# A change to a kernel

A Trainium2 kernel in Tile for eight cores. Each change is traced through the code before it is run; then its result is given, and at the end why.

## The inputs

From the reference program:

~~~python
kernel_name = 'mk_xattn_ffn_d1_seqx_r4_301bf4'
~~~

The reference program's inputs, by name, type and shape, before any split over the cores:

~~~text
x: bfloat16 [4, 512, 512]
ctx_1024: bfloat16 [4, 512, 256]
L0_xattn_Wq: bfloat16 [128, 256]
L0_xattn_bq: bfloat16 [128]
L0_xattn_Wk: bfloat16 [128, 256]
L0_xattn_bk: bfloat16 [128]
L0_ffn_gate_w: bfloat16 [512, 1536]
L0_ffn_up_w: bfloat16 [512, 1536]
L0_ffn_down_w: bfloat16 [1536, 512]
L0_ffn_gate_scale: bfloat16 [1536]
L0_ffn_up_scale: bfloat16 [1536]
L0_ffn_down_scale: bfloat16 [512]
~~~

## The kernel

This version passes the check below.

~~~python
from concourse import mybir
from concourse.libnrt import (
    TRN2_NUM_CORES_PER_NODE,
    PhysicalAddress,
    get_dma_mask_from_physical,
    logical_to_physical_core_id,
)
from concourse.masks import make_identity
BF = mybir.dt.bfloat16
F32 = mybir.dt.float32
U16 = mybir.dt.uint16
ALU = mybir.AluOpType
ACTF = mybir.ActivationFunctionType
AX = mybir.AxisListType
ET = mybir.EngineType
GROUPS = [list(range(8))]
NODE = TRN2_NUM_CORES_PER_NODE
PIECES = [(0, 0, 256), (0, 256, 256), (1, 0, 256), (1, 256, 256)]
def route_to_rank0(arm):
    rank = arm.logical % 8
    phys0 = logical_to_physical_core_id(arm.logical - rank, arm.node_id_4, trn_type="TRN2")
    return rank, PhysicalAddress.from_phys(phys0), get_dma_mask_from_physical(arm.pa.phys, phys0)
def input_shard_spec():
    ab = ("core_a", "core_b")
    return {
        "x": (ab, "hbm", None),
        "ctx_1024": (ab, None, None),
        "L0_ffn_gate_w": (ab, "hbm"),
        "L0_ffn_up_w": (ab, "hbm"),
        "L0_ffn_down_w": (ab, "hbm"),
        "L0_ffn_down_scale": ("hbm",),
    }
def kernel(tc, ins, outs):
    nc = tc.nc
    out = outs[0]
    x_d, ctx_d = ins["x"], ins["ctx_1024"]
    gw_d, uw_d, dw_d = ins["L0_ffn_gate_w"], ins["L0_ffn_up_w"], ins["L0_ffn_down_w"]
    v, a, g, pe = nc.vector, nc.scalar, nc.gpsimd, nc.tensor
    with tc.sbuf_pool(name="sb", bufs=1) as sb, tc.psum_pool(name="ps", bufs=1) as ps, tc.manual_schedule(
        engines={ET.PE, ET.DVE, ET.Activation, ET.Pool, ET.SP}
    ):
        def S(shape, dt, name):
            return sb.tile(shape, dt, name=name)
        def P(shape, dt, tag, bufs):
            return ps.tile(shape, dt, tag=tag, bufs=bufs, name="ps_" + tag)
        ctx_sb = S([128, 4, 256], BF, "ctx_sb")
        wqk_sb = S([128, 2, 256], BF, "wqk_sb")
        bqk = S([1, 2, 128], BF, "bqk")
        ones = S([1, 1], BF, "ones")
        rows = S([24, 128], BF, "rows")
        x_sb = S([128, 2, 512], BF, "x_sb")
        gw = S([128, 768], BF, "gw")
        uw = S([128, 768], BF, "uw")
        dw = S([128, 3, 256], BF, "dw")
        dsc = S([128, 256], BF, "dsc")
        ident = S([128, 128], BF, "ident")
        mhalf = S([128, 1], F32, "mhalf")
        warm = S([128, 512], BF, "warm")
        onesb = S([128, 128], BF, "onesb")
        avg = S([128, 128], BF, "avg")
        one32 = S([1, 1], F32, "one32")
        order = [(0, 0), (1, 0), (0, 1), (1, 1), (0, 2), (1, 2), (2, 0), (2, 1), (2, 2)]
        mine = [[S([128, 256], BF, f"m{w}{c}") for c in range(3)] for w in range(3)]
        allw = [[S([128, 8, 256], BF, f"aw{w}{c}") for c in range(3)] for w in range(3)]
        oall = [S([128, 7, n], BF, f"oa{q}") for q, (_, _, n) in enumerate(PIECES)]
        ob = [S([128, n], BF, f"ob{q}") for q, (_, _, n) in enumerate(PIECES)]
        cc_cm = tc.collective(
            replica_groups=GROUPS,
            sems=9 + len(PIECES),
            shared_outs=[allw[w][c][:] for w, c in order] + [o[:] for o in oall],
        )
        cc = cc_cm.__enter__()
        inc = [0]
        def send(i, dst, src):
            inc[0] = cc.remote_dma_broadcast_einops(dst[:], src[:], remote_sem=cc.sems[i], repeat="R p f -> S p R f")
        def send_w(i):
            w, c = order[i]
            send(i, allw[w][c], mine[w][c])
        ctx_v = ctx_d[0].rearrange("(k p) c -> p k c", p=128)
        rowv = lambda name: ins[name].rearrange("(o d) -> o d", o=1)
        nc.sync.dma_start(out=ctx_sb[:, 0:2, :], in_=ctx_v[:, 0:2, :])
        nc.sync.dma_start(out=wqk_sb[:, 1, :], in_=ins["L0_xattn_Wk"][:, :])
        nc.sync.dma_start(out=ctx_sb[:, 2:4, :], in_=ctx_v[:, 2:4, :])
        nc.sync.dma_start(out=wqk_sb[:, 0, :], in_=ins["L0_xattn_Wq"][:, :])
        nc.sync.dma_start(out=bqk[:, 0, :], in_=rowv("L0_xattn_bq"))
        nc.sync.dma_start(out=gw[:, 0:256], in_=gw_d[:, 0:256])
        for j in range(2):
            nc.sync.dma_start(out=x_sb[:, j, :], in_=x_d[0, j * 128:(j + 1) * 128, :])
        nc.sync.dma_start(out=uw[:, 0:256], in_=uw_d[:, 0:256])
        nc.sync.dma_start(out=gw[:, 256:768], in_=gw_d[:, 256:768])
        nc.sync.dma_start(out=uw[:, 256:768], in_=uw_d[:, 256:768])
        nc.sync.dma_start(out=dw[:], in_=dw_d.rearrange("(k p) c -> p k c", p=128))
        v.memset(warm[:], 0.0)
        v.memset(ones[:], 1.0)
        make_identity(nc, ident[:])
        g.dma_start(out=bqk[:, 1, :], in_=rowv("L0_xattn_bk"))
        g.memset(onesb[:], 1.0)
        g.memset(avg[:], 2.0 ** -9)
        g.memset(one32[:], 1.0)
        g.memset(mhalf[:], -0.5)
        nc.sync.dma_start(out=rows[0:12, :], in_=ins["L0_ffn_gate_scale"].rearrange("(o d) -> o d", d=128))
        nc.sync.dma_start(out=rows[12:24, :], in_=ins["L0_ffn_up_scale"].rearrange("(o d) -> o d", d=128))
        nc.sync.dma_start(
            out=dsc[:], in_=ins["L0_ffn_down_scale"].rearrange("(o d) -> o d", o=1).broadcast_to([128, 256])
        )
        edum = S([1, 1], F32, "edum")
        a.activation(out=edum[:], in_=warm[0:1, 0:1], func=ACTF.Exp)
        def warmup(n, cols=128, tag="x", bufs=4):
            wps = P([128, 512], F32, tag, bufs)
            for _ in range(n):
                pe.matmul(wps[:, 0:cols], lhsT=warm[:, 0:128], rhs=warm[:, 0:cols], start=True, stop=True)
        warmup(4, 512, "i", 5)
        ex = [[S([128, 256], BF, f"ex{w}{c}") for c in range(3)] for w in range(3)]
        def piece(w, c):
            return dw[:, c, :] if w == 2 else (gw, uw)[w][:, c * 256:(c + 1) * 256]
        def quant_mask(w, c):
            v.tensor_scalar(
                out=ex[w][c][:].bitcast(U16), in0=piece(w, c).bitcast(U16), scalar1=0x7F80, scalar2=None,
                op0=ALU.bitwise_and,
            )
        def quant_scale(w, c):
            v.tensor_scalar(out=ex[w][c][:], in0=ex[w][c][:], scalar1=2.0 ** -6, scalar2=24.0, op0=ALU.max, op1=ALU.mult)
        def quant_round(w, c):
            t = sb.tile([128, 256], BF, tag="qt", bufs=3, name="qt")
            g.tensor_tensor(out=t[:], in0=piece(w, c), in1=ex[w][c][:], op=ALU.add)
            g.tensor_tensor(out=mine[w][c][:], in0=t[:], in1=ex[w][c][:], op=ALU.subtract)
            if w < 2:
                send_w(order.index((w, c)))
        st1 = S([128, 2, 6], F32, "st1")
        mv1 = S([128, 2, 2], F32, "mv1")
        ve1 = S([128, 2], F32, "ve1")
        rs1 = S([128, 2], F32, "rs1")
        mhalf2 = S([128, 2], F32, "mhalf2")
        g.memset(mhalf2[:], -0.5)
        ctxT = S([128, 2, 512], BF, "ctxT")
        wT = S([128, 2, 2, 128], BF, "wT")
        qkT = S([128, 2, 512], BF, "qkT")
        bqf = S([128, 2], F32, "bqf")
        copy = lambda eng: v.tensor_copy if eng == 0 else a.copy
        def ctx_T(h, eng):
            p = P([128, 2, 256], BF, "y", 2)
            for nk in range(2):
                for ck in range(2):
                    pe.transpose(p[:, ck, nk * 128:(nk + 1) * 128], ctx_sb[:, 2 * h + nk, ck * 128:(ck + 1) * 128], ident[:])
            copy(eng)(out=ctxT[:, :, h * 256:(h + 1) * 256], in_=p[:])
        def w_T(w, eng):
            p = P([128, 2, 128], BF, "i", 5)
            for ck in range(2):
                pe.transpose(p[:, ck, :], wqk_sb[:, w, ck * 128:(ck + 1) * 128], ident[:])
            copy(eng)(out=wT[:, w, :, :], in_=p[:])
        def proj(w, h):
            p = P([128, 256], F32, "i", 5)
            for ck in range(2):
                pe.matmul(p[:], lhsT=wT[:, w, ck, :], rhs=ctxT[:, ck, h * 256:(h + 1) * 256], start=ck == 0, stop=ck == 1)
            return p
        def proj_ev(p, w, h, eng):
            o = qkT[:, w, h * 256:(h + 1) * 256]
            if eng == 0:
                v.tensor_scalar(out=o, in0=p[:], scalar1=bqf[:, w:w + 1], scalar2=None, op0=ALU.add)
            else:
                a.activation(out=o, in_=p[:], func=ACTF.Identity, bias=bqf[:, w:w + 1])
        ctx_T(0, 0)
        w_T(1, 1)
        ctx_T(1, 0)
        w_T(0, 1)
        quant_mask(0, 0)
        quant_scale(0, 0)
        quant_round(0, 0)
        bps = P([128, 2], F32, "s", 1)
        k0 = proj(1, 0)
        for w in (1, 0):
            pe.matmul(bps[:, w:w + 1], lhsT=bqk[:, w, :], rhs=ones[:], start=True, stop=True)
        v.tensor_copy(out=bqf[:], in_=bps[:])
        for j in range(2):
            v.bn_stats(out=st1[:, j, :], in_=x_sb[:, j, :])
        k1 = proj(1, 1)
        q0 = proj(0, 0)
        q1 = proj(0, 1)
        proj_ev(k0, 1, 0, 1)
        proj_ev(k1, 1, 1, 1)
        proj_ev(q0, 0, 0, 1)
        proj_ev(q1, 0, 1, 1)
        eT = [S([128, 4, 128], BF, f"eT{mt}") for mt in range(4)]
        nmax = [S([128, 1], F32, f"nmax{mt}") for mt in range(4)]
        dmax = [S([128, 128], BF, f"dmax{mt}") for mt in range(4)]
        rs = [S([128, 1], F32, f"rs{mt}") for mt in range(4)]
        xT = S([128, 4, 256], BF, "xT")
        x2T = S([128, 4, 256], BF, "x2T")
        dg1 = S([128, 2, 128], BF, "dg1")
        nmr = S([128, 2], F32, "nmr")
        rb1 = S([128, 256], F32, "rb1")
        sq = S([128, 4, 256], BF, "sq")
        onec = onesb[:, 0:1]
        E, ET_, Y = {}, {}, {}
        def energy(mt):
            E[mt] = P([128, 512], F32, "i", 5)
            pe.matmul(E[mt][:], lhsT=qkT[:, 0, mt * 128:(mt + 1) * 128], rhs=qkT[:, 1, :], start=True, stop=True)
        def rowmax(mt):
            v.tensor_reduce(out=nmax[mt][:], in_=E[mt][:], axis=AX.X, op=ALU.max, negate=True)
        def diag_max(mt):
            v.tensor_scalar(out=dmax[mt][:], in0=ident[:], scalar1=nmax[mt][:], scalar2=None, op0=ALU.mult)
        def energyT(mt):
            p = ET_[mt] = P([128, 4, 128], F32, *(("y", 2) if mt == 0 else ("i", 5)))
            for nk in range(4):
                pe.matmul(
                    p[:, nk, :], lhsT=qkT[:, 1, nk * 128:(nk + 1) * 128], rhs=qkT[:, 0, mt * 128:(mt + 1) * 128],
                    start=nk == 0, stop=False,
                )
        def sub_max(mt):
            d = dmax[mt][:].rearrange("p (o m) -> p o m", o=1).broadcast_to([128, 4, 128])
            pe.matmul(ET_[mt][:], lhsT=onesb[:], rhs=d, start=False, stop=True)
        def expo(mt):
            a.activation(out=eT[mt][:], in_=ET_[mt][:], func=ACTF.Exp)
        def x_T(j, p):
            for hk in range(4):
                pe.transpose(p[:, hk, j * 128:(j + 1) * 128], x_sb[:, j, hk * 128:(hk + 1) * 128], ident[:])
        def x_T_ev(j, p):
            a.copy(out=xT[:, :, j * 128:(j + 1) * 128], in_=p[:, :, j * 128:(j + 1) * 128])
        def xm(mt):
            p = Y[mt] = P([128, 258], F32, *(("y", 2) if mt < 2 else ("i", 5)))
            for nk in range(4):
                pe.matmul(p[:, 256:257], lhsT=eT[mt][:, nk, :], rhs=onec, start=nk == 0, stop=nk == 3)
            for nk in range(4):
                pe.matmul(p[:, 0:256], lhsT=eT[mt][:, nk, :], rhs=xT[:, nk, :], start=nk == 0, stop=nk == 3)
        def recip(mt):
            v.reciprocal(out=rs[mt][:], in_=Y[mt][:, 256:257])
        xms = [sb.tile([128, 256], BF, name=f"xm{mt}") for mt in range(4)]
        def xm_ev(mt):
            v.scalar_tensor_tensor(out=xms[mt][:], in0=Y[mt][:, 0:256], scalar=rs[mt][:], in1=rb1[:], op0=ALU.mult, op1=ALU.mult)
        def add_x(mt):
            v.tensor_tensor(out=x2T[:, mt, :], in0=xms[mt][:], in1=xT[:, mt, :], op=ALU.add)
        fT = S([128, 12, 256], BF, "fT")
        sc = S([128, 24], F32, "sc")
        rb2 = S([128, 256], F32, "rb2")
        xn2T = S([128, 4, 256], BF, "xn2T")
        x2c = S([128, 4, 256], BF, "x2c")
        waited = set()
        psi = {}
        its = [it for c in range(3) for it in (2 * c, 2 * c + 1, 6 + 2 * c, 7 + 2 * c)]
        NMUL = 6
        def need(w, c):
            i = order.index((w, c))
            if i not in waited:
                waited.add(i)
                cc.wait_inc(cc.sems[i], inc[0], acquire=[allw[w][c][:]])
        def part(it, w, hks):
            half, c, o = it // 6, (it % 6) // 2, (it % 2) * 128
            need(w, c)
            if it not in psi:
                psi[it] = [P([128, 2, 256], F32, "i", 5), 0]
            rhs = xn2T if w == 0 and its.index(it) >= NMUL else x2c
            for hk in hks:
                n = psi[it][1]
                psi[it][1] += 1
                pe.matmul(psi[it][0][:, w, :], lhsT=allw[w][c][:, hk * 2 + half, o:o + 128], rhs=rhs[:, hk, :], start=n == 0, stop=n == 7)
        def gate(it):
            s = sb.tile([128, 256], BF, tag="s", bufs=3, name="s")
            src = psi[it][0][:, 0, :]
            if its.index(it) < NMUL:
                gm = sb.tile([128, 256], F32, tag="gm", bufs=3, name="gm")
                v.tensor_tensor(out=gm[:], in0=src, in1=rb2[:], op=ALU.mult)
                src = gm[:]
            a.activation(out=s[:], in_=src, func=ACTF.Silu, scale=sc[:, it:it + 1])
            return s
        def fuse(it, s):
            v.scalar_tensor_tensor(out=fT[:, it, :], in0=psi[it][0][:, 1, :], scalar=sc[:, 12 + it:13 + it], in1=s[:], op0=ALU.mult, op1=ALU.mult)
        mm = P([128, 512], F32, "s", 1)
        energy(0)
        energy(1)
        energyT(0)
        energy(2)
        energy(3)
        for j in range(2):
            v.bn_aggr(out=mv1[:, j, :], in_=st1[:, j, :])
        quant_mask(1, 0)
        v.tensor_scalar(out=ve1[:], in0=mv1[:, :, 1], scalar1=1e-5, scalar2=None, op0=ALU.add)
        quant_scale(1, 0)
        xp = P([128, 4, 256], BF, "y", 2)
        x_T(0, xp)
        x_T(1, xp)
        x_T_ev(0, xp)
        x_T_ev(1, xp)
        g.tensor_tensor(out=rs1[:], in0=ve1[:], in1=mhalf2[:], op=ALU.pow)
        for j in range(2):
            g.tensor_tensor(out=dg1[:, j, :], in0=ident[:], in1=rs1[:, j:j + 1].broadcast_to([128, 128]), op=ALU.mult)
        quant_round(1, 0)
        rowmax(0)
        quant_mask(0, 1)
        diag_max(0)
        energyT(1)
        sub_max(0)
        expo(0)
        rowmax(1)
        v.scalar_tensor_tensor(out=nmr[:], in0=mv1[:, :, 0], scalar=-1.0, in1=rs1[:], op0=ALU.mult, op1=ALU.mult)
        diag_max(1)
        energyT(2)
        sub_max(1)
        expo(1)
        rowmax(2)
        quant_scale(0, 1)
        diag_max(2)
        rowmax(3)
        quant_mask(1, 1)
        diag_max(3)
        quant_round(0, 1)
        energyT(3)
        for j in range(2):
            pe.matmul(mm[:, j * 128:(j + 1) * 128], lhsT=onesb[:], rhs=dg1[:, j, :], start=True, stop=True)
        a.copy(out=rb1[:], in_=mm[:, 0:256])
        xm(0)
        sub_max(2)
        expo(2)
        sub_max(3)
        expo(3)
        quant_scale(1, 1)
        quant_round(1, 1)
        recip(0)
        xm_ev(0)
        xm(1)
        recip(1)
        add_x(0)
        xm_ev(1)
        xm(2)
        recip(2)
        add_x(1)
        xm_ev(2)
        xm(3)
        recip(3)
        add_x(2)
        xm_ev(3)
        quant_mask(0, 2)
        add_x(3)
        sdum = S([128, 1], F32, "sdum")
        a.activation(out=sdum[:], in_=mhalf[:], func=ACTF.Silu)
        mean = P([128, 256], F32, "y", 2)
        for mt in range(4):
            pe.matmul(mean[:], lhsT=avg[:], rhs=x2T[:, mt, :], start=mt == 0, stop=mt == 3)
        for mt in range(4):
            v.tensor_tensor(out=x2c[:, mt, :], in0=x2T[:, mt, :], in1=mean[:], op=ALU.subtract)
            a.activation(out=sq[:, mt, :], in_=x2c[:, mt, :], func=ACTF.Square)
        quant_scale(0, 2)
        quant_round(0, 2)
        quant_mask(1, 2)
        quant_scale(1, 2)
        ms = P([128, 2], F32, "s", 1)
        rs2 = S([128, 2], F32, "rs2")
        dg2 = S([128, 2, 128], BF, "dg2")
        def ln2_var():
            for j in range(2):
                for mt in range(4):
                    pe.matmul(ms[:, j:j + 1], lhsT=sq[:, mt, j * 128:(j + 1) * 128], rhs=avg[:, 0:1], start=mt == 0, stop=mt == 3)
            v.tensor_scalar(out=ve1[:], in0=ms[:], scalar1=1e-5, scalar2=None, op0=ALU.add)
            g.tensor_tensor(out=rs2[:], in0=ve1[:], in1=mhalf2[:], op=ALU.pow)
        def ln2_bcast():
            for j in range(2):
                v.tensor_scalar(out=dg2[:, j, :], in0=ident[:], scalar1=rs2[:, j:j + 1], scalar2=None, op0=ALU.mult)
            rbp = P([128, 256], F32, "s", 1)
            for j in range(2):
                pe.matmul(rbp[:, j * 128:(j + 1) * 128], lhsT=onesb[:], rhs=dg2[:, j, :], start=True, stop=True)
            a.copy(out=rb2[:], in_=rbp[:])
        scp = P([128, 24], BF, "y", 2)
        pe.transpose(scp[:], rows[:], ident[:24, :24])
        v.tensor_copy(out=sc[:], in_=scp[:])
        x2 = S([128, 2, 512], F32, "x2")
        scaled = [S([128, 256], BF, f"md{c}") for c in range(3)]
        def send_down(c):
            v.tensor_tensor(out=scaled[c][:], in0=mine[2][c][:], in1=dsc[:], op=ALU.mult)
            send(6 + c, allw[2][c], scaled[c])
        def down(q):
            j, c0, n = PIECES[q]
            h = c0 // 256
            p = P([128, n], F32, "y", 2)
            for c in range(3):
                need(2, c)
                for t in range(4):
                    pe.matmul(
                        p[:], lhsT=fT[:, 3 * t + c, j * 128:(j + 1) * 128], rhs=allw[2][c][:, 2 * t + h, :],
                        start=c == 0 and t == 0, stop=c == 2 and t == 3,
                    )
            v.scalar_tensor_tensor(out=ob[q][:], in0=p[:], scalar=rs2[:, j:j + 1], in1=x2[:, j, c0:c0 + n], op0=ALU.mult, op1=ALU.add)
        for hk in range(4):
            for n in range(2):
                for w in range(2):
                    part(its[n], w, [hk])
        ln2_var()
        for w in range(2):
            part(its[2], w, range(4))
        x2p = P([128, 2, 512], BF, "y", 2)
        for j in range(2):
            for hk in range(4):
                pe.transpose(x2p[:, j, hk * 128:(hk + 1) * 128], x2T[:, hk, j * 128:(j + 1) * 128], ident[:])
        for w in range(2):
            part(its[3], w, range(4))
        ln2_bcast()
        quant_round(1, 2)
        for hk in range(4):
            g.tensor_tensor(out=xn2T[:, hk, :], in0=x2c[:, hk, :], in1=rb2[:], op=ALU.mult)
        for w in range(2):
            part(its[4], w, range(4))
        pend = gate(its[0])
        for n, it in enumerate(its):
            cur, pend = pend, None
            if n + 1 < 12 and n < 5:
                pend = gate(its[n + 1])
            fuse(it, cur if cur is not None else gate(it))
            if n + 5 < 12:
                part(its[n + 5], 0, range(4))
                part(its[n + 5], 1, range(4))
            if n < 3:
                quant_mask(2, n)
                quant_scale(2, n)
                quant_round(2, n)
            if 1 <= n < 4:
                send_down(n - 1)
            if n in (4, 5):
                a.activation(out=x2[:, n - 4, :], in_=x2p[:, n - 4, :], func=ACTF.Identity, bias=nmr[:, n - 4:n - 3])
        for q in range(len(PIECES)):
            down(q)
        od = out.rearrange("b (s j p) c -> j p (b s) c", s=2, j=2)
        for arm in tc.SwitchCoreId([ET.Pool, ET.SP], n=512):
            rank, to, mask = route_to_rank0(arm)
            if rank:
                for q in range(len(PIECES)):
                    cc.remote_dma(
                        oall[q][:, rank - 1, :], ob[q][:], remote_sem=cc.sems[9 + q],
                        pid=to.pnc, routing_id=to.rid, dma_engine_mask=mask,
                    )
                continue
            arrivals = 0
            for r in range(1, 8):
                src = logical_to_physical_core_id(arm.logical + r, arm.node_id_4, trn_type="TRN2")
                arrivals += bin(get_dma_mask_from_physical(src, arm.pa.phys)).count("1")
            for q, (j, c0, n) in enumerate(PIECES):
                cc.wait_inc(cc.sems[9 + q], arrivals, acquire=[oall[q][:]])
                nc.sync.dma_start(out=od[j, :, 0, c0:c0 + n], in_=ob[q][:])
                nc.sync.dma_start(out=od[j, :, 1:8, c0:c0 + n], in_=oall[q][:])
        cc_cm.__exit__(None, None, None)
~~~

## The check

Each version is built for the chip and then run in the instruction-level simulator with its race detector on. The run must end, and the outputs must be finite and agree with the reference within bounds. A version can fail by a data race, a semaphore race, a deadlock, NaN or inf, wrong values, a read of memory that it has not written, or a refusal by the build. The simulator fills memory that was never written with NaN and refuses most reads of bytes that still belong to an earlier tile. Tile gives a tile its slot at its first write; tiles of one tag take their slots in the order in which the code first writes them, while other ready work may be reordered; a deadlock over slots is found when the kernel is built. The race detector takes semaphore waits and drains, with what follows from them, as order. Queue order serves between TensorE's matmuls and transposes, except in the row-tile case below; on another engine it does not order a compute instruction's write after an earlier compute instruction's read, whatever the distance. It also counts as data races, when nothing orders them, two engines on one PSUM bank and 32-partition quadrant, reads included; two matmuls from different row tiles of one tiling mode into one bank and quadrant; and two Pool instructions in which different Q7 cores both read or both write the same 16 partitions, the cores being counted from each operand's start partition. A wait on an engine's compute instruction covers its earlier compute instructions. Most reads of SBUF or PSUM bytes last written under another tensor's name are refused, padding included.

## Change 1, to the kernel above

~~~diff
--- before.py
+++ after.py
@@ -25,8 +25,8 @@
     return {
         "x": (ab, "hbm", None),
         "ctx_1024": (ab, None, None),
-        "L0_ffn_gate_w": (ab, "hbm"),
-        "L0_ffn_up_w": (ab, "hbm"),
+        "L0_ffn_gate_w": (None, ab),
+        "L0_ffn_up_w": (None, ab),
         "L0_ffn_down_w": (ab, "hbm"),
         "L0_ffn_down_scale": ("hbm",),
     }
@@ -49,8 +49,7 @@
         ones = S([1, 1], BF, "ones")
         rows = S([24, 128], BF, "rows")
         x_sb = S([128, 2, 512], BF, "x_sb")
-        gw = S([128, 768], BF, "gw")
-        uw = S([128, 768], BF, "uw")
+        wsh = S([128, 4, 384], BF, "wsh")
         dw = S([128, 3, 256], BF, "dw")
         dsc = S([128, 256], BF, "dsc")
         ident = S([128, 128], BF, "ident")
@@ -59,23 +58,22 @@
         onesb = S([128, 128], BF, "onesb")
         avg = S([128, 128], BF, "avg")
         one32 = S([1, 1], F32, "one32")
-        order = [(0, 0), (1, 0), (0, 1), (1, 1), (0, 2), (1, 2), (2, 0), (2, 1), (2, 2)]
-        mine = [[S([128, 256], BF, f"m{w}{c}") for c in range(3)] for w in range(3)]
-        allw = [[S([128, 8, 256], BF, f"aw{w}{c}") for c in range(3)] for w in range(3)]
+        order = [(c, h) for c in range(3) for h in range(2)] + [("d", c) for c in range(3)]
+        mine = {k: S([128, 256], BF, f"m{k[0]}{k[1]}") for k in order}
+        allw = {k: S([128, 8, 256], BF, f"aw{k[0]}{k[1]}") for k in order}
         oall = [S([128, 7, n], BF, f"oa{q}") for q, (_, _, n) in enumerate(PIECES)]
         ob = [S([128, n], BF, f"ob{q}") for q, (_, _, n) in enumerate(PIECES)]
         cc_cm = tc.collective(
             replica_groups=GROUPS,
             sems=9 + len(PIECES),
-            shared_outs=[allw[w][c][:] for w, c in order] + [o[:] for o in oall],
+            shared_outs=[allw[k][:] for k in order] + [o[:] for o in oall],
         )
         cc = cc_cm.__enter__()
         inc = [0]
-        def send(i, dst, src):
-            inc[0] = cc.remote_dma_broadcast_einops(dst[:], src[:], remote_sem=cc.sems[i], repeat="R p f -> S p R f")
-        def send_w(i):
-            w, c = order[i]
-            send(i, allw[w][c], mine[w][c])
+        def send(k):
+            inc[0] = cc.remote_dma_broadcast_einops(
+                allw[k][:], mine[k][:], remote_sem=cc.sems[order.index(k)], repeat="R p f -> S p R f"
+            )
         ctx_v = ctx_d[0].rearrange("(k p) c -> p k c", p=128)
         rowv = lambda name: ins[name].rearrange("(o d) -> o d", o=1)
         nc.sync.dma_start(out=ctx_sb[:, 0:2, :], in_=ctx_v[:, 0:2, :])
@@ -83,12 +81,14 @@
         nc.sync.dma_start(out=ctx_sb[:, 2:4, :], in_=ctx_v[:, 2:4, :])
         nc.sync.dma_start(out=wqk_sb[:, 0, :], in_=ins["L0_xattn_Wq"][:, :])
         nc.sync.dma_start(out=bqk[:, 0, :], in_=rowv("L0_xattn_bq"))
-        nc.sync.dma_start(out=gw[:, 0:256], in_=gw_d[:, 0:256])
+        def load_w(c0, c1):
+            for arm in tc.SwitchCoreId([ET.SP], n=128):
+                src = uw_d if arm.logical % 2 else gw_d
+                nc.sync.dma_start(out=wsh[:, :, c0:c1], in_=src[:, c0:c1].rearrange("(h p) c -> p h c", p=128))
+        load_w(0, 128)
         for j in range(2):
             nc.sync.dma_start(out=x_sb[:, j, :], in_=x_d[0, j * 128:(j + 1) * 128, :])
-        nc.sync.dma_start(out=uw[:, 0:256], in_=uw_d[:, 0:256])
-        nc.sync.dma_start(out=gw[:, 256:768], in_=gw_d[:, 256:768])
-        nc.sync.dma_start(out=uw[:, 256:768], in_=uw_d[:, 256:768])
+        load_w(128, 384)
         nc.sync.dma_start(out=dw[:], in_=dw_d.rearrange("(k p) c -> p k c", p=128))
         v.memset(warm[:], 0.0)
         v.memset(ones[:], 1.0)
@@ -110,22 +110,48 @@
             for _ in range(n):
                 pe.matmul(wps[:, 0:cols], lhsT=warm[:, 0:128], rhs=warm[:, 0:cols], start=True, stop=True)
         warmup(4, 512, "i", 5)
-        ex = [[S([128, 256], BF, f"ex{w}{c}") for c in range(3)] for w in range(3)]
-        def piece(w, c):
-            return dw[:, c, :] if w == 2 else (gw, uw)[w][:, c * 256:(c + 1) * 256]
-        def quant_mask(w, c):
-            v.tensor_scalar(
-                out=ex[w][c][:].bitcast(U16), in0=piece(w, c).bitcast(U16), scalar1=0x7F80, scalar2=None,
-                op0=ALU.bitwise_and,
+        ex = [S([128, 512], BF, f"ex{c}") for c in range(3)]
+        dex = S([128, 768], BF, "dex")
+        qw = [S([128, 512], BF, f"qw{c}") for c in range(3)]
+        qd = [S([128, 256], BF, f"qd{c}") for c in range(3)]
+        dwf = dw[:].rearrange("p k c -> p (k c)")
+        h4 = lambda ap: ap.rearrange("p (h k) -> p h k", k=128)
+        def mask(out, w):
+            v.tensor_scalar(out=out.bitcast(U16), in0=w.bitcast(U16), scalar1=0x7F80, scalar2=None, op0=ALU.bitwise_and)
+        def scale(e):
+            v.tensor_scalar(out=e, in0=e, scalar1=2.0 ** -6, scalar2=24.0, op0=ALU.max, op1=ALU.mult)
+        def quant_mask(c):
+            mask(h4(ex[c][:]), wsh[:, :, c * 128:(c + 1) * 128])
+        def quant_scale(c):
+            scale(ex[c][:])
+        def round_add(eng, c, h):
+            t = sb.tile([128, 256], BF, tag="qt", bufs=4, name="qt")
+            hs = slice(h * 256, (h + 1) * 256)
+            eng.tensor_tensor(out=h4(t[:]), in0=wsh[:, 2 * h:2 * h + 2, c * 128:(c + 1) * 128], in1=h4(ex[c][:, hs]), op=ALU.add)
+            return t
+        def round_sub(eng, c, h, t):
+            hs = slice(h * 256, (h + 1) * 256)
+            eng.tensor_tensor(out=qw[c][:, hs], in0=t[:], in1=ex[c][:, hs], op=ALU.subtract)
+        def quant_round(c):
+            for h in range(2):
+                round_sub(g, c, h, round_add(g, c, h))
+        def col_mean(c, p):
+            for hk in range(4):
+                pe.matmul(p, lhsT=avg[:], rhs=qw[c][:, hk * 128:(hk + 1) * 128], start=hk == 0, stop=hk == 3)
+        def send_centred(c, h, p):
+            v.tensor_tensor(
+                out=h4(mine[c, h][:]), in0=h4(qw[c][:, h * 256:(h + 1) * 256]),
+                in1=p.rearrange("p (o k) -> p o k", o=1).broadcast_to([128, 2, 128]), op=ALU.subtract,
             )
-        def quant_scale(w, c):
-            v.tensor_scalar(out=ex[w][c][:], in0=ex[w][c][:], scalar1=2.0 ** -6, scalar2=24.0, op0=ALU.max, op1=ALU.mult)
-        def quant_round(w, c):
-            t = sb.tile([128, 256], BF, tag="qt", bufs=3, name="qt")
-            g.tensor_tensor(out=t[:], in0=piece(w, c), in1=ex[w][c][:], op=ALU.add)
-            g.tensor_tensor(out=mine[w][c][:], in0=t[:], in1=ex[w][c][:], op=ALU.subtract)
-            if w < 2:
-                send_w(order.index((w, c)))
+            send((c, h))
+        def down_round(c):
+            t = sb.tile([128, 256], BF, tag="qt", bufs=4, name="qt")
+            e = dex[:, c * 256:(c + 1) * 256]
+            g.tensor_tensor(out=t[:], in0=dw[:, c, :], in1=e, op=ALU.add)
+            g.tensor_tensor(out=qd[c][:], in0=t[:], in1=e, op=ALU.subtract)
+        def send_down(c):
+            v.tensor_tensor(out=mine["d", c][:], in0=qd[c][:], in1=dsc[:], op=ALU.mult)
+            send(("d", c))
         st1 = S([128, 2, 6], F32, "st1")
         mv1 = S([128, 2, 2], F32, "mv1")
         ve1 = S([128, 2], F32, "ve1")
@@ -163,16 +189,19 @@
         w_T(1, 1)
         ctx_T(1, 0)
         w_T(0, 1)
-        quant_mask(0, 0)
-        quant_scale(0, 0)
-        quant_round(0, 0)
+        quant_mask(0)
         bps = P([128, 2], F32, "s", 1)
         k0 = proj(1, 0)
         for w in (1, 0):
             pe.matmul(bps[:, w:w + 1], lhsT=bqk[:, w, :], rhs=ones[:], start=True, stop=True)
         v.tensor_copy(out=bqf[:], in_=bps[:])
-        for j in range(2):
-            v.bn_stats(out=st1[:, j, :], in_=x_sb[:, j, :])
+        quant_scale(0)
+        tA = round_add(g, 0, 0)
+        round_sub(g, 0, 0, tA)
+        tB = round_add(v, 0, 1)
+        v.bn_stats(out=st1[:, 0, :], in_=x_sb[:, 0, :])
+        round_sub(v, 0, 1, tB)
+        v.bn_stats(out=st1[:, 1, :], in_=x_sb[:, 1, :])
         k1 = proj(1, 1)
         q0 = proj(0, 0)
         q1 = proj(0, 1)
@@ -183,7 +212,7 @@
         eT = [S([128, 4, 128], BF, f"eT{mt}") for mt in range(4)]
         nmax = [S([128, 1], F32, f"nmax{mt}") for mt in range(4)]
         dmax = [S([128, 128], BF, f"dmax{mt}") for mt in range(4)]
-        rs = [S([128, 1], F32, f"rs{mt}") for mt in range(4)]
+        rs = [S([128, 1], F32, f"rsum{mt}") for mt in range(4)]
         xT = S([128, 4, 256], BF, "xT")
         x2T = S([128, 4, 256], BF, "x2T")
         dg1 = S([128, 2, 128], BF, "dg1")
@@ -199,6 +228,8 @@
             v.tensor_reduce(out=nmax[mt][:], in_=E[mt][:], axis=AX.X, op=ALU.max, negate=True)
         def diag_max(mt):
             v.tensor_scalar(out=dmax[mt][:], in0=ident[:], scalar1=nmax[mt][:], scalar2=None, op0=ALU.mult)
+        def shift():
+            v.scalar_tensor_tensor(out=nmr[:], in0=mv1[:, :, 0], scalar=-1.0, in1=rs1[:], op0=ALU.mult, op1=ALU.mult)
         def energyT(mt):
             p = ET_[mt] = P([128, 4, 128], F32, *(("y", 2) if mt == 0 else ("i", 5)))
             for nk in range(4):
@@ -233,26 +264,26 @@
         sc = S([128, 24], F32, "sc")
         rb2 = S([128, 256], F32, "rb2")
         xn2T = S([128, 4, 256], BF, "xn2T")
-        x2c = S([128, 4, 256], BF, "x2c")
         waited = set()
         psi = {}
-        its = [it for c in range(3) for it in (2 * c, 2 * c + 1, 6 + 2 * c, 7 + 2 * c)]
-        NMUL = 6
-        def need(w, c):
-            i = order.index((w, c))
-            if i not in waited:
-                waited.add(i)
-                cc.wait_inc(cc.sems[i], inc[0], acquire=[allw[w][c][:]])
-        def part(it, w, hks):
-            half, c, o = it // 6, (it % 6) // 2, (it % 2) * 128
-            need(w, c)
+        its = [3 * t + c for c in range(3) for t in range(4)]
+        NMUL = 8
+        def need(k):
+            if k not in waited:
+                waited.add(k)
+                cc.wait_inc(cc.sems[order.index(k)], inc[0], acquire=[allw[k][:]])
+        def part(n, w, hks):
+            c, t = n // 4, n % 4
+            it = its[n]
             if it not in psi:
-                psi[it] = [P([128, 2, 256], F32, "i", 5), 0]
-            rhs = xn2T if w == 0 and its.index(it) >= NMUL else x2c
+                psi[it] = [P([128, 2, 256], F32, *(("y", 2) if n == 5 else ("i", 5))), 0]
+            rhs = xn2T if w == 0 and n >= NMUL else x2T
             for hk in hks:
-                n = psi[it][1]
+                need((c, hk // 2))
+                k = psi[it][1]
                 psi[it][1] += 1
-                pe.matmul(psi[it][0][:, w, :], lhsT=allw[w][c][:, hk * 2 + half, o:o + 128], rhs=rhs[:, hk, :], start=n == 0, stop=n == 7)
+                o = (hk % 2) * 128
+                pe.matmul(psi[it][0][:, w, :], lhsT=allw[c, hk // 2][:, 2 * t + w, o:o + 128], rhs=rhs[:, hk, :], start=k == 0, stop=k == 7)
         def gate(it):
             s = sb.tile([128, 256], BF, tag="s", bufs=3, name="s")
             src = psi[it][0][:, 0, :]
@@ -265,155 +296,153 @@
         def fuse(it, s):
             v.scalar_tensor_tensor(out=fT[:, it, :], in0=psi[it][0][:, 1, :], scalar=sc[:, 12 + it:13 + it], in1=s[:], op0=ALU.mult, op1=ALU.mult)
         mm = P([128, 512], F32, "s", 1)
+        cm = [mm[:, 256:384], mm[:, 384:512], mm[:, 0:128]]
+        xp = P([128, 4, 256], BF, "y", 2)
+        x_T(0, xp)
+        x_T(1, xp)
         energy(0)
         energy(1)
         energyT(0)
         energy(2)
         energy(3)
-        for j in range(2):
-            v.bn_aggr(out=mv1[:, j, :], in_=st1[:, j, :])
-        quant_mask(1, 0)
-        v.tensor_scalar(out=ve1[:], in0=mv1[:, :, 1], scalar1=1e-5, scalar2=None, op0=ALU.add)
-        quant_scale(1, 0)
-        xp = P([128, 4, 256], BF, "y", 2)
-        x_T(0, xp)
-        x_T(1, xp)
+        col_mean(0, cm[0])
+        energyT(1)
         x_T_ev(0, xp)
         x_T_ev(1, xp)
-        g.tensor_tensor(out=rs1[:], in0=ve1[:], in1=mhalf2[:], op=ALU.pow)
-        for j in range(2):
-            g.tensor_tensor(out=dg1[:, j, :], in0=ident[:], in1=rs1[:, j:j + 1].broadcast_to([128, 128]), op=ALU.mult)
-        quant_round(1, 0)
         rowmax(0)
-        quant_mask(0, 1)
+        for j in range(2):
+            v.bn_aggr(out=mv1[:, j, :], in_=st1[:, j, :])
         diag_max(0)
-        energyT(1)
         sub_max(0)
         expo(0)
+        v.tensor_scalar(out=ve1[:], in0=mv1[:, :, 1], scalar1=1e-5, scalar2=None, op0=ALU.add)
+        g.tensor_tensor(out=rs1[:], in0=ve1[:], in1=mhalf2[:], op=ALU.pow)
+        for j in range(2):
+            g.tensor_tensor(out=dg1[:, j, :], in0=ident[:], in1=rs1[:, j:j + 1].broadcast_to([128, 128]), op=ALU.mult)
         rowmax(1)
-        v.scalar_tensor_tensor(out=nmr[:], in0=mv1[:, :, 0], scalar=-1.0, in1=rs1[:], op0=ALU.mult, op1=ALU.mult)
+        send_centred(0, 0, cm[0])
         diag_max(1)
         energyT(2)
         sub_max(1)
         expo(1)
         rowmax(2)
-        quant_scale(0, 1)
+        send_centred(0, 1, cm[0])
         diag_max(2)
-        rowmax(3)
-        quant_mask(1, 1)
-        diag_max(3)
-        quant_round(0, 1)
         energyT(3)
+        sub_max(2)
         for j in range(2):
             pe.matmul(mm[:, j * 128:(j + 1) * 128], lhsT=onesb[:], rhs=dg1[:, j, :], start=True, stop=True)
         a.copy(out=rb1[:], in_=mm[:, 0:256])
+        expo(2)
         xm(0)
-        sub_max(2)
-        expo(2)
+        xm(1)
+        rowmax(3)
+        quant_mask(1)
+        diag_max(3)
         sub_max(3)
         expo(3)
-        quant_scale(1, 1)
-        quant_round(1, 1)
+        quant_scale(1)
+        quant_round(1)
         recip(0)
         xm_ev(0)
-        xm(1)
+        xm(2)
         recip(1)
         add_x(0)
         xm_ev(1)
-        xm(2)
         recip(2)
         add_x(1)
+        for n in range(2):
+            for w in range(2):
+                part(n, w, [0])
+        xm(3)
+        col_mean(1, cm[1])
         xm_ev(2)
-        xm(3)
         recip(3)
         add_x(2)
         xm_ev(3)
-        quant_mask(0, 2)
+        send_centred(1, 0, cm[1])
         add_x(3)
+        quant_mask(2)
+        quant_scale(2)
+        quant_round(2)
         sdum = S([128, 1], F32, "sdum")
         a.activation(out=sdum[:], in_=mhalf[:], func=ACTF.Silu)
-        mean = P([128, 256], F32, "y", 2)
-        for mt in range(4):
-            pe.matmul(mean[:], lhsT=avg[:], rhs=x2T[:, mt, :], start=mt == 0, stop=mt == 3)
-        for mt in range(4):
-            v.tensor_tensor(out=x2c[:, mt, :], in0=x2T[:, mt, :], in1=mean[:], op=ALU.subtract)
-            a.activation(out=sq[:, mt, :], in_=x2c[:, mt, :], func=ACTF.Square)
-        quant_scale(0, 2)
-        quant_round(0, 2)
-        quant_mask(1, 2)
-        quant_scale(1, 2)
-        ms = P([128, 2], F32, "s", 1)
+        for w in range(2):
+            part(2, w, [0])
+        for hk in (1, 2):
+            for n in range(3):
+                for w in range(2):
+                    part(n, w, [hk])
+        scp = P([128, 24], BF, "y", 2)
+        pe.transpose(scp[:], rows[:], ident[:24, :24])
+        x2p = P([128, 2, 512], BF, "y", 2)
+        for j in range(2):
+            for hk in range(4):
+                pe.transpose(x2p[:, j, hk * 128:(hk + 1) * 128], x2T[:, hk, j * 128:(j + 1) * 128], ident[:])
+        for n in range(3):
+            for w in range(2):
+                part(n, w, [3])
+        st2 = S([128, 2, 6], F32, "st2")
+        mv2 = S([128, 2, 2], F32, "mv2")
         rs2 = S([128, 2], F32, "rs2")
         dg2 = S([128, 2, 128], BF, "dg2")
-        def ln2_var():
-            for j in range(2):
-                for mt in range(4):
-                    pe.matmul(ms[:, j:j + 1], lhsT=sq[:, mt, j * 128:(j + 1) * 128], rhs=avg[:, 0:1], start=mt == 0, stop=mt == 3)
-            v.tensor_scalar(out=ve1[:], in0=ms[:], scalar1=1e-5, scalar2=None, op0=ALU.add)
-            g.tensor_tensor(out=rs2[:], in0=ve1[:], in1=mhalf2[:], op=ALU.pow)
-        def ln2_bcast():
-            for j in range(2):
-                v.tensor_scalar(out=dg2[:, j, :], in0=ident[:], scalar1=rs2[:, j:j + 1], scalar2=None, op0=ALU.mult)
-            rbp = P([128, 256], F32, "s", 1)
-            for j in range(2):
-                pe.matmul(rbp[:, j * 128:(j + 1) * 128], lhsT=onesb[:], rhs=dg2[:, j, :], start=True, stop=True)
-            a.copy(out=rb2[:], in_=rbp[:])
-        scp = P([128, 24], BF, "y", 2)
-        pe.transpose(scp[:], rows[:], ident[:24, :24])
+        for j in range(2):
+            v.bn_stats(out=st2[:, j, :], in_=x2p[:, j, :])
+        for j in range(2):
+            v.bn_aggr(out=mv2[:, j, :], in_=st2[:, j, :])
+        send_centred(1, 1, cm[1])
+        v.tensor_scalar(out=ve1[:], in0=mv2[:, :, 1], scalar1=1e-5, scalar2=None, op0=ALU.add)
+        g.tensor_tensor(out=rs2[:], in0=ve1[:], in1=mhalf2[:], op=ALU.pow)
+        shift()
         v.tensor_copy(out=sc[:], in_=scp[:])
+        mask(dex[:], dwf)
+        scale(dex[:])
+        for w in range(2):
+            part(3, w, range(4))
+        col_mean(2, cm[2])
+        for h in range(2):
+            send_centred(2, h, cm[2])
+        for w in range(2):
+            part(4, w, range(4))
+        for j in range(2):
+            v.tensor_scalar(out=dg2[:, j, :], in0=ident[:], scalar1=rs2[:, j:j + 1], scalar2=None, op0=ALU.mult)
+        rbp = P([128, 256], F32, "s", 1)
+        for j in range(2):
+            pe.matmul(rbp[:, j * 128:(j + 1) * 128], lhsT=onesb[:], rhs=dg2[:, j, :], start=True, stop=True)
+        a.copy(out=rb2[:], in_=rbp[:])
+        down_round(0)
+        for hk in range(4):
+            g.tensor_tensor(out=xn2T[:, hk, :], in0=x2T[:, hk, :], in1=rb2[:], op=ALU.mult)
         x2 = S([128, 2, 512], F32, "x2")
-        scaled = [S([128, 256], BF, f"md{c}") for c in range(3)]
-        def send_down(c):
-            v.tensor_tensor(out=scaled[c][:], in0=mine[2][c][:], in1=dsc[:], op=ALU.mult)
-            send(6 + c, allw[2][c], scaled[c])
+        for w in range(2):
+            part(5, w, range(4))
         def down(q):
             j, c0, n = PIECES[q]
             h = c0 // 256
             p = P([128, n], F32, "y", 2)
             for c in range(3):
-                need(2, c)
+                need(("d", c))
                 for t in range(4):
                     pe.matmul(
-                        p[:], lhsT=fT[:, 3 * t + c, j * 128:(j + 1) * 128], rhs=allw[2][c][:, 2 * t + h, :],
+                        p[:], lhsT=fT[:, 3 * t + c, j * 128:(j + 1) * 128], rhs=allw["d", c][:, 2 * t + h, :],
                         start=c == 0 and t == 0, stop=c == 2 and t == 3,
                     )
             v.scalar_tensor_tensor(out=ob[q][:], in0=p[:], scalar=rs2[:, j:j + 1], in1=x2[:, j, c0:c0 + n], op0=ALU.mult, op1=ALU.add)
-        for hk in range(4):
-            for n in range(2):
-                for w in range(2):
-                    part(its[n], w, [hk])
-        ln2_var()
-        for w in range(2):
-            part(its[2], w, range(4))
-        x2p = P([128, 2, 512], BF, "y", 2)
-        for j in range(2):
-            for hk in range(4):
-                pe.transpose(x2p[:, j, hk * 128:(hk + 1) * 128], x2T[:, hk, j * 128:(j + 1) * 128], ident[:])
-        for w in range(2):
-            part(its[3], w, range(4))
-        ln2_bcast()
-        quant_round(1, 2)
-        for hk in range(4):
-            g.tensor_tensor(out=xn2T[:, hk, :], in0=x2c[:, hk, :], in1=rb2[:], op=ALU.mult)
-        for w in range(2):
-            part(its[4], w, range(4))
         pend = gate(its[0])
         for n, it in enumerate(its):
             cur, pend = pend, None
-            if n + 1 < 12 and n < 5:
+            if n + 1 < NMUL:
                 pend = gate(its[n + 1])
             fuse(it, cur if cur is not None else gate(it))
-            if n + 5 < 12:
-                part(its[n + 5], 0, range(4))
-                part(its[n + 5], 1, range(4))
-            if n < 3:
-                quant_mask(2, n)
-                quant_scale(2, n)
-                quant_round(2, n)
-            if 1 <= n < 4:
-                send_down(n - 1)
-            if n in (4, 5):
-                a.activation(out=x2[:, n - 4, :], in_=x2p[:, n - 4, :], func=ACTF.Identity, bias=nmr[:, n - 4:n - 3])
+            if n + 6 < 12:
+                for w in range(2):
+                    part(n + 6, w, range(4))
+            if n in (1, 2):
+                down_round(n)
+            if 2 <= n < 5:
+                send_down(n - 2)
+            if n in (6, 7):
+                a.activation(out=x2[:, n - 6, :], in_=x2p[:, n - 6, :], func=ACTF.Identity, bias=nmr[:, n - 6:n - 5])
         for q in range(len(PIECES)):
             down(q)
         od = out.rearrange("b (s j p) c -> j p (b s) c", s=2, j=2)
~~~

### Trace

1. The hunks, in order.
- Shard spec: gate and up weights become `(None, ab)`, all 512 rows by 384 columns per core.
- Tiles: `wsh` [128,4,384] replaces `gw`/`uw`; `order`, `mine` and `allw` become keyed by (c,h) and ("d",c); `send(k)`.
- Loads: `load_w` inside `tc.SwitchCoreId([ET.SP], n=128)`.
- Quantisation: `ex`, `dex`, `qw`, `qd`, views `h4`, `qt` with 4 buffers, `col_mean` on PE, `send_centred` on DVE.
- Early schedule: half of chunk 0 is rounded on DVE; the `rs` tiles are renamed `rsum`; `nmr` moves into `shift()`.
- FFN: `x2c` goes, `its = 3t+c`, `NMUL = 8`, item 5 takes PSUM tag "y", and a distance of 6 replaces 5.
- Middle: `mm` (tag "s") also holds `cm`; `st2`/`mv2` replace `mean`, `sq` and `ms`; transposes and sends move.
- Last loop: new trip numbers for down rounding, sends and `x2`.

2. Do the indices still name the same mathematics? The old lhsT used slot `hk * 2 + half`, so rank = 2*ab + hbm. Now rank 2t+w holds columns 384t to 384t+383, of gate for even and up for odd ranks through `arm.logical % 2`. `part` reads `2 * t + w`. Item 3t+c covers columns 128(3t+c), which is the index of the rows in `sc` and of `fT[:, 3 * t + c, ...]` in `down`. For n=0: c=0, t=0, it=0. For n=5: c=1, t=1, it=4. For n=11: c=2, t=3, it=11. All twelve are hit. Row block hk sits in `qw[c][:, hk*128:...]`, goes to half h=hk//2 at offset (hk%2)*128, and `part` reads the same. This closes.

3. Is moving the centring from x to W valid? `avg` is 2^-9 and `col_mean` sums four 128-row blocks, so every output partition holds the column mean over 512 rows. Then x·(W−mean) equals (x−mean)·W. `nmr` adds one constant per sequence row, which centred weights cancel; `x2` adds it later by `bias=nmr`. Variance from `bn_stats` on `x2p` does not depend on that constant. The centred weight is rounded once to bf16, as `x2c` was before. The rb2 factor: n<8 multiplies in `gate`, n≥8 uses `xn2T` for w=0 only, and up gets its factor from `rs2` in `down`. No value changes beyond rounding.

4. Operands. `send_centred` has one PSUM input (fp32, step-0 broadcast) and one SBUF input, with SBUF output; the Trainium skill's PSUM page permits one PSUM tensor input to VectorE. `bn_stats` reads bf16 from PSUM, and narrow reads are allowed there; its length stays 512. `round_add(g, ...)` uses SBUF only. `wsh[:, :, c*128:...]` is [128,4,128] and matches `h4(ex)`. `dwf` is 768 wide, like `dex`. All operands start at partition 0, so neither quadrants nor Q7 core ownership differ. This closes.

5. Writers before readers. `load_w(0,128)` fills chunk 0, `load_w(128,384)` chunks 1 and 2; the arms differ only in source, and each writes the same range once per core. Do arms writing the same bytes need order? Only one arm executes; the closing switch already writes `od` from many rank-0 arms. `qw[0]` halves come from `round_sub(g,...)` and `round_sub(v,...)`, both before `col_mean(0, ...)`. `qw[1]` is complete at `quant_round(1)`, before `col_mean(1)`; `qw[2]` likewise. `qd[n]` comes from `down_round`: 0 before the loop, 1 and 2 at n=1, 2; `send_down(n-2)` runs at n=2, 3, 4, after each. `dex` is masked and scaled before `down_round(0)`.

6. Same names? Was `rs{mt}` a trap? The old `rs1` and `rs2` names coincided with the statistics tiles of those names. `shift()` now reads `rs1` after `recip(1)`, but `rs` is named `rsum{mt}`, so the statistic survives. `mv1` is still intact; only `ve1` is reused, after Pool's `rs1` read. `md0` to `md2` now belong to `mine` only, since `scaled` is gone. No clash.

7. The `mm` bank. `cm[0]` = columns 256:384, `cm[1]` = 384:512, `cm[2]` = 0:128. `col_mean(0)` writes; both `send_centred(0,h,...)` precede the dg1 matmuls in the code. Those matmuls' start clears bits over the bank, not data, and no group is open. `rb1` is copied, then `col_mean(1)` writes 384:512, and `col_mean(2)` overwrites 0:128 after that copy and after `send_centred(1,1,...)`. Can ACT, DVE and PE meet in the bank? Tile serialises same-bank pairs of two engines within a tensor. `rbp` takes the one "s" slot after the last `send_centred(2,h)`. Closed.

8. "y" slots, two. Sequence: ctx_T(0), ctx_T(1), xp, ET0, Y0, Y1, scp, x2p, item 5, downs. xp takes a freed ctx slot; Y0 and Y1 follow `x_T_ev` and `expo(0)`; scp and x2p follow `xm_ev(0)` and `xm_ev(1)`. Item 5 follows `v.tensor_copy(out=sc[:]...)`, which frees scp. down(0) uses item 5's slot after fuse at n=5, down(1) x2p's after n=7. Closed.

9. "i" slots, five. E0..E3 plus ET1 make 5, with the projections already evacuated. ET2 follows rowmax(0) and rowmax(1). At xm(3) the live ones are Y2, items 0 and 1, and Y3: four. Items 0 to 4 then fill five. In the loop, n=0 fuses 0 and starts 6; through n=4, fusing 4 and starting 10, the live set is 6,7,8,9,10. At n=5 `fuse` releases item 5, a "y" slot, and `part(11)` wants an "i" slot: none is free.

10. Does that close a cycle? `part(11)` waits for `fuse(its[6])`, written later, at n=6. That DVE instruction needs part(6), issued on PE at n=0, and gate 6. Before it DVE does gate 7's multiply, needing part(7), issued at n=1. The Silu instructions on ACT need those multiplies only. None needs PE work at or after part(11). `down` follows on PE, and `need` for chunk 2 was passed at part(8). The code-order rule concerns first writes within a tag; DVE and ACT work can proceed. So PE stalls, then continues. It is a delay, not a loop. Item 6 is the only borrower: n=6 onward starts no new item.

11. Is an accumulation group broken? Each item tile gets eight matmuls counted by `psi[it][1]`, start at 0 and stop at 7. Only the first clears; w=1's first finds clear bits and overwrites disjoint columns. Items have separate banks, so interleaving items 0, 1, 2 by hk is harmless. hk=0 of items 0 and 1 follows `add_x(0)`; hk=1 and 2 follow all `add_x`.

12. Semaphores across cores. `order` has 6+3=9 keys, so indices 0..8; the pieces use 9+q. Each key is sent once and waited on once, with equal transfer shapes, so `inc[0]` stays the increment of every key. Sends (0,0) and (0,1) precede `need((0,0))`; (1,0), (1,1) precede part(4); (2,·) precede part(8); the downs precede `need(("d", c))`. Every rank runs the same order, so no wait precedes its own send.

13. `qt` tiles are consumed by the next subtract, with four slots; `s` and `gm` hold at most two live of three. SBUF growth is small.

14. Weighing: no fault was met. The riskiest new access is item 11's first write with all five "i" slots held; it closes because `fuse(its[6])` depends only on PE work issued before it. The mid-kernel core switch leaves some doubt. The forecast is a pass.

Verdict before the run: it passes the check (chance of passing: 82 in 100).

### Result

The version passed the check.

## Why change 1 passed

A near version deadlocked:

~~~text
concourse.bass_interp.DeadlockException: Deadlock detected!
Tile rs1_516 (needed by I-643, InstReciprocal from kernel.py::257) is waiting for a slot of tag 'rs1' (without tag= or offset=, a tile's tag is its name) of pool 'sb' (bufs=1); all of that tag's slots are held by rs1_446.
If the tiles on a line above must be live at the same time, raise bufs= for their tag or give some of them another tag.
Core 0, ins I-644, InstTensorTensor from kernel.py::262 deadlocked waiting for instruction I-643, InstReciprocal from kernel.py::257 to start in instruction I-644
[cut]
~~~

From that version to this one:

~~~diff
--- before.py
+++ after.py
@@ -213,5 +213,5 @@
         nmax = [S([128, 1], F32, f"nmax{mt}") for mt in range(4)]
         dmax = [S([128, 128], BF, f"dmax{mt}") for mt in range(4)]
-        rs = [S([128, 1], F32, f"rs{mt}") for mt in range(4)]
+        rs = [S([128, 1], F32, f"rsum{mt}") for mt in range(4)]
         xT = S([128, 4, 256], BF, "xT")
         x2T = S([128, 4, 256], BF, "x2T")
~~~

The place where the change could most easily have broken is the tile name. The message states the rule: "without tag= or offset=, a tile's tag is its name", and pool `sb` has `bufs=1`, so two tiles named `rs1` share one slot.

The statistic `rs1 = S([128, 2], F32, "rs1")` is written on Pool by the `ALU.pow` line. In the kernel before the change its last reader, the `nmr` line, stood right after `rowmax(1)`, ahead of `recip(1)`. A reciprocal tile also named `rs1` could therefore take the slot in time.

The change moves that read into `shift()`, called after `bn_stats` on `x2p`, long after `recip(1)`. With `f"rs{mt}"` kept, the near version's `rs1_516`, written by the InstReciprocal I-643, waits for `rs1_446`. The last reader of `rs1_446`, `shift()`, stands behind it on VectorE, so nothing can free the slot. I-644, an InstTensorTensor, likely `add_x(0)`, then waits for I-643 to start.

`f"rsum{mt}"` gives the four tiles their own tags, so `rs1` can stay live until `shift()`. The name `rs2`, also shared before, is separated too. Since the build finds this deadlock, the near version gives no program for a chip.

The trace in hindsight. Step 6 decided it: it saw that `shift()` reads `rs1` after `recip(1)` and that `rsum{mt}` separates the names. The near run shows the danger there was a slot that could never be freed.

Step 10 is false in "Item 6 is the only borrower": the late taker is item 11, which waits for item 6's slot. Items 6 to 10 take the slots of items 0 to 4, each already fused.

Step 13's "SBUF growth is small" holds: per partition `qw` adds 3072 bytes and the fourth `qt` buffer 512, while dropping `x2c` frees 2048, so the use rises slightly.

Step 14 ranked item 11's first write as riskiest; the near run shows the name was the closer danger. The pass settles, for the simulator, item 11's wait and the mid-kernel `SwitchCoreId` doubt.

To carry over. When a change moves a tile's last read later, check whether another tile of the same name (hence the same tag) in a `bufs=1` pool is first written between the old place and the new one on the same engine.
